# A change to a kernel

A Trainium2 kernel in raw Bass. Each change is traced through the code before it is run; then its result is given, and at the end why.

## The inputs

From the reference program:

~~~python
kernel_name = 'mk_decoder_preln_d1_seqx_r4_4040d3'
~~~

The reference program's inputs, by name, type and shape:

~~~text
x: float32 [16, 128, 256]
ctx_1024: float32 [16, 128, 256]
L0_attn_w_q: float32 [256, 256]
L0_attn_w_k: float32 [256, 256]
L0_attn_w_v: float32 [256, 256]
L0_xattn_Wq: float32 [8, 128, 256]
L0_xattn_bq: float32 [8, 128]
L0_xattn_Wk: float32 [8, 128, 256]
L0_xattn_bk: float32 [8, 128]
L0_xattn_Wv: float32 [8, 128, 256]
L0_xattn_bv: float32 [8, 128]
L0_xattn_Wc: float32 [256, 1024]
L0_xattn_bc: float32 [256]
L0_ffn_rw1: float32 [256, 256]
L0_ffn_rb1: float32 [256]
L0_ffn_rw2: float32 [256, 8]
L0_ffn_rb2: float32 [8]
L0_ffn_ew1: float32 [8, 256, 512]
L0_ffn_eb1: float32 [8, 512]
L0_ffn_ew2: float32 [8, 512, 256]
L0_ffn_eb2: float32 [8, 256]
~~~

## The kernel

This version passes the check below. Parts that the changes do not touch are left out, as marked.

~~~python
from contextlib import ExitStack
import numpy as np
import concourse.bass as bass
from concourse import mybir
F32 = mybir.dt.float32
F16 = mybir.dt.float16
BF16 = mybir.dt.bfloat16
U32 = mybir.dt.uint32
ALU = mybir.AluOpType
ACT = mybir.ActivationFunctionType
AX = mybir.AxisListType.X
P = 128
B, L, D = 16, 128, 256
GB = 4
G = B // GB
TOK = GB * L
KC = D // P
# ... lines 18 to 20 left out
E, HID = 8, 512
EPS = 1e-5
NEG = -1e30
# ... lines 24 to 37 left out
def attention_phase(nc, shared, dram, debug_out=None):
# ... lines 39 to 42 left out
    ident, iota8 = cols["ident"], cols["iota8"]
    with ExitStack() as ctx:
        def sb(name, shape, dt=F32):
            return ctx.enter_context(nc.sbuf_tensor(name, shape, dt))
        def bank(name):
            return ctx.enter_context(nc.psum_tensor(name, [P, 512], F32))
        def sem(name):
            return ctx.enter_context(nc.semaphore(name))
# ... lines 51 to 61 left out
        cst = sb("cst", [P, 2 * P + 5 * P])
        cosT = cst[:, 0:P]
        sinT = cst[:, P:2 * P]
        masks = sb("masks", [P, 5, P], BF16)
        identb = sb("identb", [P, P], BF16)
# ... lines 67 to 72 left out
        xTh, xTl, cTh, cTl = (room.take(KC, TOK) for _ in range(4))
        nh, nl, cl = (room.take(GB, D) for _ in range(3))
# ... lines 75 to 82 left out
        mx2, nm2, sum2, inv2 = (sb(n, [P, 2, 4]) for n in ("mx2", "nm2", "sum2", "inv2"))
        oT = sb("oT", [P, 2, H, P])
        x1, x2 = sb("x1", [P, GB, D]), sb("x2", [P, GB, D])
# ... lines 86 to 96 left out
        wvf = v2[:, 2:4, :]
        r1f = x2[:, 0:2, :]
        wqf = qT[:, 0:4, :].rearrange("p a b -> p (a b)").rearrange("p (c n) -> p c n", c=KC)
        tpA, tpB, pj0, pj1, sc0, sc1, ov, op = (
            bank(n) for n in ("tpA", "tpB", "pj0", "pj1", "sc0", "sc1", "ov", "op"))
        pj, sc = (pj0, pj1), (sc0, sc1)
        tpA_full, tpA_free = sem("tpA_full"), sem("tpA_free")
        tpB_full, tpB_free = sem("tpB_full"), sem("tpB_free")
        pj_full, pj_free = (sem("pj0_full"), sem("pj1_full")), (sem("pj0_free"), sem("pj1_free"))
        sc_full, sc_free = (sem("sc0_full"), sem("sc1_full")), (sem("sc0_free"), sem("sc1_free"))
        ov_full, ov_free = sem("ov_full"), sem("ov_free")
        op_full, op_free = sem("op_full"), sem("op_free")
        TPA, TPB, PJ, SC, OV, OP = 8, 7, 14, (8, 6), 10, 6
        LAST = (SC[0] * G - 3, SC[1] * G - 2)
        const_in, w1_in, wk_in, wv_in, wq_in = (sem(n) for n in ("const_in", "w1_in", "wk_in", "wv_in", "wq_in"))
        wc_in, r_in, xg_in, cg_in, table_in, bc_in = (
            sem(n) for n in ("wc_in", "r_in", "xg_in", "cg_in", "table_in", "bc_in"))
        ready, nhalf_set = sem("ready"), sem("nhalf_set")
        w1_hi, w1_lo, w2_hi, w2_lo, r1_hi, r1_lo = (
            sem(n) for n in ("w1_hi", "w1_lo", "w2_hi", "w2_lo", "r1_hi", "r1_lo"))
        ln = {k: {s: sem(f"ln{k}_{s}") for s in ("stats", "aggr", "var", "pow", "rstd", "xn", "hi", "lo")}
              for k in (1, 2, 3)}
        c_hi, c_lo = sem("c_hi"), sem("c_lo")
        rope_add = sem("rope_add")
        max1, neg1, inv1_done, x1_bias = (
            sem(n) for n in ("max1", "neg1", "inv1_done", "x1_bias"))
        max2, neg2, inv2_done, norm2, x2_done = (
            sem(n) for n in ("max2", "neg2", "inv2_done", "norm2", "x2_done"))
        base_done, r_tanh, r_xb, r_hid = (sem(n) for n in ("base_done", "r_tanh", "r_xb", "r_hid"))
        lg_done, top8, top8i, gdiff, gexp, gsum, gate1, gate2, ixf_done, hot, wrow, wrow2 = (
            sem(n) for n in ("lg_done", "top8", "top8i", "gdiff", "gexp", "gsum", "gate1", "gate2",
                             "ixf_done", "hot", "wrow", "wrow2"))
        kept, dbg, waited = sem("kept"), sem("dbg"), sem("waited")
# ... lines 130 to 134 left out
        def _(sp):
# ... lines 136 to 141 left out
            sp.dma_start(cst[:], consts).then_inc(table_in, 16)
            sp.dma_start(bias[:], xbias).then_inc(table_in, 16)
            sp.dma_start(wvf, w2a[:, :, 1024:2048]).then_inc(wv_in, 16)
            sp.dma_start(wqf, w2a[:, :, 2048:3072]).then_inc(wq_in, 16)
# ... lines 146 to 151 left out
            with sp.Fori(1, G) as g:
# ... lines 153 to 165 left out
            if debug_out is not None:
# ... lines 167 to 170 left out
        def _(pool):
            pool.memset(nhalf[:], -0.5).then_inc(nhalf_set, 1)
            pool.wait_ge(nhalf_set, 1)
            def power(k, n):
                pool.wait_ge(ln[k]["var"], n + 1)
                pool.tensor_tensor(rstd[:], veps[:], nhalf[:], ALU.pow).then_inc(ln[k]["pow"], 1)
            def front(g, r=None):
                for i, dst in enumerate((qr, kr)):
                    pool.wait_ge(pj_free[0], PJ * g + i + 1)
                    pool.wait_ge(pj_free[1], PJ * g + i + 1)
                    if r is not None:
                        pool.wait_ge(max1, g)
# ... lines 183 to 197 stand in the diff
                                     (TPA * g + 4, TPB * g + 3)[n % 2] + (n - 2) // 2 + 1)
                    pool.wait_ge(inv2_done, 8 * g + n + 1)
                    pool.tensor_tensor(pn2[:, n % 2], p2[:, n % 2],
                                       inv2[:, n % 2, :].unsqueeze(2).to_broadcast([P, 4, P]), ALU.mult)\
                        .then_inc(norm2, 1)
            power(1, 0)
            pool.wait_ge(bc_in, 16)
            front(0)
            with pool.Fori(0, G - 1) as g:
# ... lines 207 to 209 left out
            power(3, G - 1)
        @block.scalar
        def _(act):
            copy = lambda out, in_, scale=1.0: act.activation(out, in_, ACT.Copy, scale=scale)
            def high(k, n, dst):
                act.wait_ge(ln[k]["xn"], n + 1)
                copy(dst, xn[:]).then_inc(ln[k]["hi"], 1)
            def early(g):
                act.wait_ge(tpA_full, TPA * (g - 1) + 4)
# ... lines 219 to 229 stand in the diff
                    act.wait_ge(pj_full[s], PJ * g + 2 + 4 * kind + j // 2 + 1)
                    if kind == 1:
                        h0 = 512 * (j % 2)
                        copy(v2[:, j // 2, h0:h0 + 512], pj[s][:], DOWN).then_inc(pj_free[s], 1)
                    else:
                        out, b = ((kT, H + j), None, (qT, j))[kind]
                        act.activation(out[:, j, :], pj[s][:], ACT.Identity, bias=bias[:, b:b + 1],
                                       scale=DOWN).then_inc(pj_free[s], 1)
# ... lines 238 to 248 left out
            def weights_high(i, q, src):
                act.wait_ge(q, 16)
                copy(w2h[:, :, 1024 * i:1024 * i + 1024], src, UP).then_inc(w2_hi, 1)
            def front(g, r=None):
                for i, (bank_, full, free, use) in enumerate(((ov, ov_full, ov_free, OV * g), (op, op_full, op_free, OP * g))):
                    act.wait_ge(full, use + 1)
# ... lines 255 to 272 stand in the diff
                    act.wait_ge(sc_full[0], SC[0] * r + 7)
                    copy(rTh[:], sc0[:].bitcast(F16)).then_inc(sc_free[0], 1)
                project(g, 1, range(4))
                if r is not None:
                    act.wait_ge(rope_add, 2 * g + 2)
                    router(r, SC[0] * r + 6, SC[1] * r + 4)
                else:
# ... lines 280 to 287 stand in the diff
                    gate_exp(r)
# ... lines 289 to 296 stand in the diff
                    act.wait_ge(neg2, 8 * g + n + 1)
                    for i in range(4):
                        last = act.activation(p2[:, s, i, :], sc[s][:, i * P:(i + 1) * P], ACT.Exp,
                                              bias=nm2[:, s, i:i + 1], scale=1.0,
# ... lines 301 to 314 stand in the diff
                back(g, True)
                front(g + 1, g)
            back(G - 1, False)
            for i in range(4):
                act.wait_ge(up_in[i], 16)
                copy(up_h[:, 2 * i:2 * i + 2].rearrange("p e c n -> p e (c n)"), up_f[:, 2 * i:2 * i + 2, :],
# ... lines 321 to 323 left out
            copy(rTh[:], sc0[:].bitcast(F16)).then_inc(sc_free[0], 1)
# ... lines 325 to 327 left out
        def _(dve):
            def norm(k, n, src):
                for b in range(GB):
                    last = dve.bn_stats(stats[:, b, :], src[:, b, :])
                last.then_inc(ln[k]["stats"], 1)
                dve.wait_ge(ln[k]["stats"], n + 1)
                dve.sem_inc(waited, 1)
                for b in range(GB):
                    last = dve.bn_aggr(mv[:, b, :], stats[:, b, :])
                last.then_inc(ln[k]["aggr"], 1)
                dve.wait_ge(ln[k]["aggr"], n + 1)
                dve.tensor_scalar(veps[:], mv[:, :, 1], EPS, None, ALU.add).then_inc(ln[k]["var"], 1)
            def normed(k, n, src):
                dve.wait_ge(ln[k]["pow"], n + 1)
                dve.tensor_scalar(rstd_up[:], rstd[:], UP, None, ALU.mult).then_inc(ln[k]["rstd"], 1)
                dve.wait_ge(ln[k]["rstd"], n + 1)
                for b in range(GB):
                    last = dve.tensor_scalar(xn[:, b, :], src[:, b, :], mv[:, b, 0:1], rstd_up[:, b:b + 1],
                                             ALU.subtract, ALU.mult)
                last.then_inc(ln[k]["xn"], 1)
            def low(k, n, hi, dst):
                dve.wait_ge(ln[k]["xn"], n + 1)
                dve.wait_ge(ln[k]["hi"], n + 1)
                dve.tensor_tensor(dst, xn[:], hi, ALU.subtract).then_inc(ln[k]["lo"], 1)
            def context_low(g):
                dve.wait_ge(c_hi, g + 1)
                dve.scalar_tensor_tensor(out=cl[:], in0=cg[:], scalar=UP, in1=ch[:], op0=ALU.mult,
                                         op1=ALU.subtract).then_inc(c_lo, 1)
            def early(g, part):
                if part == 0:
                    dve.wait_ge(xg_in, 16 * (g + 1))
                    norm(1, g, xg)
                elif part == 1:
                    normed(1, g, xg)
                else:
                    dve.wait_ge(tpB_full, TPB * (g - 1) + 3)
                    low(1, g, nh[:], nl[:])
                    context_low(g)
            def turned(g, part):
                dve.wait_ge(tpB_full, TPB * g + 1 + part)
                dve.tensor_copy((xTl, cTl)[part][:], tpB[:].bitcast(F16)).then_inc(tpB_free, 1)
            def weights_low2(i, src):
                dve.wait_ge(w2_hi, i + 1)
                dve.scalar_tensor_tensor(out=w2l[:, :, 1024 * i:1024 * i + 1024], in0=src, scalar=UP,
                                         in1=w2h[:, :, 1024 * i:1024 * i + 1024], op0=ALU.mult,
                                         op1=ALU.subtract).then_inc(w2_lo, 1)
            def weights_low(i):
                dve.wait_ge(up_hi, i + 1)
                dve.scalar_tensor_tensor(out=up_l[:, 2 * i:2 * i + 2].rearrange("p e c n -> p e (c n)"),
                                         in0=up_f[:, 2 * i:2 * i + 2, :], scalar=UP,
                                         in1=up_h[:, 2 * i:2 * i + 2].rearrange("p e c n -> p e (c n)"),
                                         op0=ALU.mult, op1=ALU.subtract).then_inc(up_lo, 1)
            def rows_low(r):
                normed(3, r, x2)
                dve.wait_ge(ln[3]["xn"], r + 1)
                dve.scalar_tensor_tensor(out=base[:, bass.ds(r * GB, GB), :], in0=xn[:], scalar=1.0 / UP, in1=x2[:],
                                         op0=ALU.mult, op1=ALU.add).then_inc(base_done, 1)
                low(3, r, row[:, :, 0:D], row[:, :, D:2 * D])
            def router_turned(r, u1):
                dve.wait_ge(sc_full[1], u1 + 1)
                dve.tensor_copy(rTl[:], sc1[:].bitcast(F16)).then_inc(sc_free[1], 1)
            def router(r, u0, u1):
                for m in range(KC):
                    dve.wait_ge(r_tanh, KC * r + m + 1)
                    dve.tensor_scalar(xb[:, m, :], sc[m][:], DOWN, rb1s[:, m:m + 1], ALU.mult, ALU.add)\
                        .then_inc(sc_free[m], 1)
                    dve.wait_ge(sc_free[m], (u0, u1)[m] + 2)
                    dve.scalar_tensor_tensor(out=xb[:, m, :], in0=th[:, m, :], scalar=1.0, in1=xb[:, m, :],
                                             op0=ALU.add, op1=ALU.mult).then_inc(r_hid, 1)
            def choose(r, u0):
                dve.wait_ge(sc_full[0], u0 + 3)
                dve.scalar_tensor_tensor(out=lg[:], in0=sc0[:, 0:GB * E].rearrange("p (b e) -> p b e", b=GB),
                                         scalar=0.5, in1=rb2s[:].unsqueeze(1).to_broadcast([P, GB, E]),
                                         op0=ALU.mult, op1=ALU.add).then_inc(sc_free[0], 1)
                dve.wait_ge(sc_free[0], u0 + 3)
# ... lines 403 to 412 left out
                iob = iota8.unsqueeze(1).to_broadcast([P, GB, E])
# ... lines 414 to 417 left out
                dve.tensor_tensor(m1[:], iob, ixf[:, :, 0:1].to_broadcast([P, GB, E]), ALU.is_equal)
                dve.tensor_tensor(m2[:], iob, ixf[:, :, 1:2].to_broadcast([P, GB, E]), ALU.is_equal).then_inc(hot, 1)
                dve.wait_ge(gexp, r + 1)
                dve.tensor_scalar(gs[:], ge[:], 1.0, None, ALU.add).then_inc(gsum, 1)
                dve.wait_ge(gsum, r + 1)
                dve.reciprocal(g1[:], gs[:]).then_inc(gate1, 1)
                dve.wait_ge(gate1, r + 1)
                dve.tensor_tensor(g2[:], ge[:], g1[:], ALU.mult).then_inc(gate2, 1)
# ... lines 426 to 428 left out
                dve.tensor_tensor(m1[:], m1[:], g1[:].unsqueeze(2).to_broadcast([P, GB, E]), ALU.mult)
                dve.tensor_tensor(m2[:], m2[:], g2[:].unsqueeze(2).to_broadcast([P, GB, E]), ALU.mult)\
                    .then_inc(wrow, 1)
                dve.wait_ge(wrow, r + 1)
                dve.tensor_tensor(wcols, m1[:], m2[:], ALU.add).then_inc(wrow2, 1)
            def front(g, r=None):
                cosb = cosT.unsqueeze(1).to_broadcast([P, GB, P])
                sinb = sinT.unsqueeze(1).to_broadcast([P, GB, P])
                for i in range(2):
                    if r is not None or i:
                        dve.wait_ge(rope_add, 2 * g + i)
                    for half in range(2):
                        dve.wait_ge(pj_full[half], PJ * g + i + 1)
                        src = pj[half][:].rearrange("p (b t) -> p b t", b=GB)
                        dve.tensor_tensor(rope[:, 3 * half].rearrange("p (b t) -> p b t", b=GB), src, cosb, ALU.mult)
# ... lines 444 to 454 stand in the diff
                dve.wait_ge(max1, g + 1)
                dve.tensor_scalar(nm1[:], mx1[:], -ATTN_SCALE, None, ALU.mult).then_inc(neg1, 1)
                dve.wait_ge(sc_free[0], s1)
                dve.reciprocal(inv1[:], sum1[:]).then_inc(inv1_done, 1)
                if r is not None:
                    router_turned(r, SC[1] * r + 4)
                else:
                    weights_low2(2, wqf)
                dve.wait_ge(inv1_done, g + 1)
                for i, (bank_, full, free, use) in enumerate(((ov, ov_full, ov_free, OV * g), (op, op_full, op_free, OP * g))):
                    dve.wait_ge(full, use + 2)
                    for b in (2 * i, 2 * i + 1):
                        last = dve.scalar_tensor_tensor(out=x1[:, b, :], in0=bank_[:, (b % 2) * D:(b % 2 + 1) * D],
                                                        scalar=inv1[:, b:b + 1], in1=xg[:, b, :],
                                                        op0=ALU.mult, op1=ALU.add)
# ... lines 470 to 472 left out
                norm(2, g, x1)
                normed(2, g, x1)
                if r is not None:
                    router(r, SC[0] * r + 6, SC[1] * r + 4)
                else:
                    dve.wait_ge(r1_hi, 1)
                    dve.scalar_tensor_tensor(out=r1l[:], in0=r1f, scalar=UP, in1=r1h[:], op0=ALU.mult,
                                             op1=ALU.subtract).then_inc(r1_lo, 1)
                low(2, g, nh[:], nl[:])
                dve.wait_ge(tpB_full, TPB * g + 3)
                dve.tensor_copy(xTl[:], tpB[:].bitcast(F16)).then_inc(tpB_free, 1)
# ... lines 484 to 490 stand in the diff
                        dve.tensor_reduce(mx2[:, s, :], sc[s][:].rearrange("p (b t) -> p b t", b=4), AX, ALU.max)\
                            .then_inc(max2, 1)
                        dve.wait_ge(max2, 8 * g + n + 1)
                        dve.tensor_scalar(nm2[:, s, :], mx2[:, s, :], -1.0, None, ALU.mult).then_inc(neg2, 1)
                    if n == 0:
                        for j in (6, 7):
# ... lines 497 to 508 stand in the diff
                        dve.wait_ge(full, ((TPA * g + 4), (TPB * g + 3))[m % 2] + m // 2 + 1)
                        if m >= 2:
                            dve.wait_ge(ov_full, OV * g + 2 + m - 1)
                        dve.tensor_copy(pT2[:, m % 2].rearrange("p a b -> p (a b)"), src[:]).then_inc(free, 1)
                    if 3 <= n < 11:
# ... lines 514 to 518 left out
                        dve.tensor_tensor(oT[:, (m // 2) % 2, hh:hh + 4, :],
                                          ov[:].rearrange("p (b t) -> p b t", b=4),
                                          bias[:, 2 * H + hh:2 * H + hh + 4].unsqueeze(2).to_broadcast([P, 4, P]),
                                          ALU.add).then_inc(ov_free, 1)
                    if n >= 6 and n % 2 == 0:
                        b = (n - 6) // 2
                        if b == 0:
# ... lines 526 to 533 stand in the diff
                        weights_low(0)
                dve.wait_ge(op_free, OP * (g + 1))
            dve.wait_ge(xg_in, 16)
            norm(1, 0, xg)
# ... lines 538 to 554 stand in the diff
                front(g + 1, g)
            back(G - 1, False)
            norm(3, G - 1, x2)
            rows_low(G - 1)
# ... lines 559 to 565 left out
        def _(pe):
            def transposes(bankA, bankB, hi, lo, fullA, fullB):
                for dst, src, full in ((bankA, hi, fullA), (bankB, lo, fullB)):
                    view = dst[:].bitcast(F16)
# ... lines 570 to 579 left out
            def turn_tokens(g, after=True):
                pe.wait_ge(ln[1]["hi"], g + 1)
                pe.wait_ge(ln[1]["lo"], g + 1)
                if after:
                    pe.wait_ge(tpA_free, TPA * g)
                    pe.wait_ge(tpB_free, TPB * g)
                transposes(tpA, tpB, lambda b, c: nh[:, b, c * P:(c + 1) * P],
                           lambda b, c: nl[:, b, c * P:(c + 1) * P], tpA_full, tpB_full)
            def turn_context(g):
                pe.wait_ge(tpA_free, TPA * g + 1)
# ... lines 590 to 592 left out
                transposes(tpA, tpB, lambda b, c: ch[:, b, c * P:(c + 1) * P],
                           lambda b, c: cl[:, b, c * P:(c + 1) * P], tpA_full, tpB_full)
            def project(g, kind, js):
                for j in js:
                    pe.wait_ge(pj_free[j % 2], PJ * g + 2 + 4 * kind + j // 2)
                    if kind == 1:
                        b, n0 = j // 2, 1024 + 512 * (j % 2)
                        last = three(pj[j % 2][:],
                                     lambda c: cTh[:, c, b * P:(b + 1) * P], lambda c: cTl[:, c, b * P:(b + 1) * P],
                                     lambda c: w2h[:, c, n0:n0 + 512], lambda c: w2l[:, c, n0:n0 + 512])
                    else:
                        n0 = 1024 * kind + P * j
                        src = (cTh, cTl) if kind == 0 else (xTh, xTl)
                        last = three(pj[j % 2][:],
                                     lambda c: w2h[:, c, n0:n0 + P], lambda c: w2l[:, c, n0:n0 + P],
                                     lambda c: src[0][:, c, :], lambda c: src[1][:, c, :])
                    last.then_inc(pj_full[j % 2], 1)
            def turn_rows(r, u0, u1):
                pe.wait_ge(ln[3]["hi"], r + 1)
                pe.wait_ge(ln[3]["lo"], r + 1)
                pe.wait_ge(sc_free[0], u0)
                pe.wait_ge(sc_free[1], u1)
                transposes(sc0, sc1, lambda b, c: row[:, b, c * P:(c + 1) * P],
                           lambda b, c: row[:, b, D + c * P:D + (c + 1) * P], sc_full[0], sc_full[1])
            def router_hidden(r, u0, u1):
                pe.wait_ge(sc_free[0], u0 + 1)
                pe.wait_ge(sc_free[1], u1 + 1)
# ... lines 620 to 622 left out
            def logits(r, u0):
                pe.wait_ge(r_hid, KC * (r + 1))
                pe.wait_ge(sc_free[0], u0 + 2)
# ... lines 626 to 630 left out
            def front(g, r=None):
                pe.wait_ge(tpA_free, TPA * g + 1)
                pe.wait_ge(tpB_free, TPB * g + 1)
                for i in range(4):
# ... lines 635 to 638 left out
                    three(pj[i % 2][:], lambda c: w1h[:, c, i * P:(i + 1) * P], lambda c: w1l[:, c, i * P:(i + 1) * P],
                          lambda c: xTh[:, c, :], lambda c: xTl[:, c, :]).then_inc(pj_full[i % 2], 1)
# ... lines 641 to 652 left out
                pe.wait_ge(tpA_free, TPA * g + 2)
# ... lines 654 to 656 left out
                if r is None:
                    pe.wait_ge(ready, 2)
                else:
                    pe.wait_ge(sc_free[0], SC[0] * r + 5)
# ... lines 661 to 671 left out
                else:
                    pe.wait_ge(sc_free[0], 1)
                for b in range(GB):
                    last = pe.transpose(tpA[:, b * P:(b + 1) * P], p1[:, b, :], ident)
                last.then_inc(tpA_full, 1)
# ... lines 677 to 680 left out
                pe.wait_ge(tpA_free, TPA * g + 3)
# ... lines 682 to 697 left out
            def back(g, more):
                pe.wait_ge(tpA_free, TPA * g + 4)
                pe.wait_ge(tpB_free, TPB * g + 3)
                project(g, 2, range(6))
                for n in range(8 + 4):
                    if n < 8:
                        s, b, h0 = n % 2, n // 2, 4 * (n % 2)
                        t = slice(b * P, (b + 1) * P)
                        if n != 1:
                            pe.wait_ge(sc_free[s], (SC[0] * g + 1, SC[1] * g)[s] + n // 2)
# ... lines 708 to 718 left out
                    if 2 <= n < 10:
# ... lines 720 to 722 left out
                        pe.wait_ge(norm2, 8 * g + m + 1)
# ... lines 724 to 727 left out
                    if 3 <= n < 11:
                        m = n - 3
                        b, h0 = m // 2, 4 * (m % 2)
                        free, use = ((tpA_free, TPA * g + 4), (tpB_free, TPB * g + 3))[m % 2]
# ... lines 732 to 738 left out
                    if n == 10 and more:
# ... lines 740 to 748 left out
                if more:
                    turn_context(g + 1)
            pe.wait_ge(ready, 1)
# ... lines 752 to 761 left out
            with pe.Fori(0, G - 1) as g:
                back(g, True)
                front(g + 1, g)
            back(G - 1, False)
            turn_rows(G - 1, *LAST)
# ... lines 767 to 773 stand in the diff
CONSTS = (("before", P), ("iota_p", P), ("iota_t", TILES), ("steps", B), ("less", E * E), ("token", B), ("iota8", E),
          ("ident", P))
def expert_phase(nc, shared, dram, out):
# ... lines 777 to 779 left out
    before, iota_p, iota_t, steps, less, token, iota8 = (cols[k] for k, _ in CONSTS[:7])
    with ExitStack() as ctx:
        def sb(name, shape, dt=F32):
            return ctx.enter_context(nc.sbuf_tensor(name, shape, dt))
        def bank(name):
            return ctx.enter_context(nc.psum_tensor(name, [P, 512], F32))
        def sem(name):
            return ctx.enter_context(nc.semaphore(name))
        down = sb("down", [P, E, MC, D])
        b1 = sb("b1", [P, E * MC])
        b2f, b2h, b2l = sb("b2f", [2, E * D]), sb("b2h", [2, E * D], F16), sb("b2l", [2, E * D], F16)
        ones2 = sb("ones2", [2, P], F16)
        hot = sb("hot", [P, 2, B, E])
        both = sb("both", [P, B, E], F16)
        beforeh, onesh = sb("beforeh", [P, P], F16), sb("onesh", [P, P], F16)
        iotah = sb("iotah", [P, P], F16)
        over = sb("over", [P, E, B])
        ntiles, mixed, first, last_t, first_s = (sb("ntiles", [P, E]), sb("mixed", [P, E, E]), sb("first", [P, E]),
                                                 sb("last_t", [P, E]), sb("first_s", [P, E]))
        count = sb("count", [P, E])
# ... lines 800 to 808 stand in the diff
        below, texp = sb("below", [P, TILES, E]), sb("texp", [P, TILES])
        texp_i = sb("texp_i", [P, TILES], mybir.dt.int32)
        got = [sb(f"got{s}", [P, RW], U32) for s in range(SLOTS)]
        xt = [sb(f"xt{s}", [P, 4, P], F16) for s in range(SLOTS)]
# ... lines 813 to 816 left out
        rank = bank("rank")
        table = bank("table")
        tp = rank
# ... lines 820 to 826 stand in the diff
        gathered = [sem(f"gathered{s}") for s in range(SLOTS)]
        scattered = [sem(f"scattered{s}") for s in range(SLOTS)]
        tp_full, tp_free = sem("tp_full"), sem("tp_free")
        h_full, silu_done = sem("h_full"), sem("silu_done")
        y_full, y_free = sem("y_full"), sem("y_free")
        z_in, out_done = [sem(f"z_in{g}") for g in range(G)], sem("out_done")
        summed, fin_done = sem("summed"), sem("fin_done")
# ... lines 834 to 837 left out
        def _(sp):
# ... lines 839 to 841 left out
            sp.wait_ge(b2_lo, 1)
            sp.dma_start(b2h[1:2, :], b2l[1:2, :]).then_inc(b2_lo_in, 16)
            for s in range(SLOTS):
                sp.wait_ge(scattered[s], 16 * (TILES // SLOTS))
# ... lines 846 to 852 left out
        def _(pool):
            def gather(t):
                s = t % SLOTS
                if t >= SLOTS:
                    pool.wait_ge(tp_free, t - SLOTS + 1)
                pool.indirect_dma_start(got[s][:], None, rows,
                                        bass.IndirectOffsetOnAxis(src_row[:, t:t + 1], 0),
# ... lines 860 to 868 stand in the diff
            pool.wait_ge(idx_done, 1)
            for t in range(TILES):
                gather(t)
                if t >= SLOTS:
                    scatter(t - SLOTS)
            for t in range(TILES - SLOTS, TILES):
                scatter(t)
        @block.scalar
        def _(act):
            act.wait_ge(small_in, 32)
            act.activation(b2f[:], b2f[:], ACT.Copy, scale=UP).then_inc(b2_up, 1)
            act.wait_ge(b2_up, 1)
            act.activation(b2h[:], b2f[:], ACT.Copy).then_inc(b2_hi, 1)
            act.preload_act_table(ACT.Silu)
            act.wait_ge(texp_done, 1)
            with act.Fori(0, TILES // SLOTS) as i:
# ... lines 885 to 891 left out
            for s in range(SLOTS):
                act.wait_ge(scattered[s], 16 * (TILES // SLOTS))
# ... lines 894 to 899 left out
        def _(dve):
            step = [0]
            def done(ins):
                step[0] += 1
                ins.then_inc(chain, 1)
                dve.wait_ge(chain, step[0])
# ... lines 906 to 908 left out
            for k in range(2):
                ins = dve.tensor_tensor(hot[:, k], iota8.unsqueeze(1).to_broadcast([P, B, E]),
                                        eidx[:, :, k:k + 1].to_broadcast([P, B, E]), ALU.is_equal)
            done(ins)
            done(dve.tensor_tensor(both[:], hot[:, 0], hot[:, 1], ALU.add))
            dve.memset(ones2[:], 1.0 / UP)
            dve.tensor_copy(iotah[:], iota_p)
            for k in range(2):
                ins = dve.tensor_scalar(signed[:, k, :], token, 1.0 - 2.0 * k, None, ALU.mult)
            done(ins)
            dve.wait_ge(rank_full, 1)
            done(dve.tensor_copy(count[:], rank[:, B * E:(B + 1) * E]))
            done(dve.tensor_tensor(over[:], count[:].unsqueeze(2).to_broadcast([P, E, B]),
                                   steps.unsqueeze(1).to_broadcast([P, E, B]), ALU.is_gt))
            done(dve.tensor_reduce(ntiles[:], over[:], AX, ALU.add))
            done(dve.tensor_tensor(mixed[:], ntiles[:].unsqueeze(1).to_broadcast([P, E, E]),
                                   less.rearrange("p (a b) -> p a b", a=E), ALU.mult))
            done(dve.tensor_reduce(first[:], mixed[:], AX, ALU.add))
            done(dve.tensor_scalar(first_s[:], first[:], float(P), None, ALU.mult))
            done(dve.tensor_tensor(place[:], rank[:, 0:B * E].rearrange("p (b e) -> p b e", b=B),
                                   first_s[:].unsqueeze(1).to_broadcast([P, B, E]), ALU.add))
            done(dve.tensor_tensor(placed[:].rearrange("p k b e -> p k (b e)"),
                                   hot[:].rearrange("p k b e -> p k (b e)"),
                                   place[:].rearrange("p b e -> p (b e)").unsqueeze(1).to_broadcast([P, 2, B * E]),
                                   ALU.mult))
            done(dve.tensor_reduce(slot[:], placed[:].rearrange("p k b e -> p (k b) e"), AX, ALU.add))
            done(dve.tensor_copy(sloti[:], slot[:]))
            dve.tensor_scalar(ti[:], sloti[:], 7, None, ALU.arith_shift_right)
            done(dve.tensor_scalar(ri[:], sloti[:], P - 1, None, ALU.bitwise_and))
            dve.tensor_copy(tf[:], ti[:])
# ... lines 939 to 949 stand in the diff
            done(dve.tensor_reduce(texp[:], below[:], AX, ALU.add))
# ... lines 951 to 965 stand in the diff
                dve.tensor_copy(xt[s][:].rearrange("p a b -> p (a b)"), tp[:].bitcast(F16)[:, 0:4 * P])
                if after:
                    dve.wait_ge(y_free, t - SLOTS + 2)
                dve.tensor_copy(gate[s][:], got[s][:].bitcast(F32)[:, bass.ds(e + D, 1)]).then_inc(tp_free, 1)
            def weigh(t, s, n, after=True):
# ... lines 971 to 973 left out
                dve.tensor_scalar(ys[s][:], yb[s][:, 0:D], gate[s][:], None, ALU.mult).then_inc(y_free, 1)
# ... lines 975 to 979 left out
            with dve.Fori(1, TILES // SLOTS - 1) as i:
# ... lines 981 to 984 left out
            t = TILES - SLOTS
            take(t + 2, 2)
            for s in range(SLOTS):
                weigh(t + s, s, TILES // SLOTS - 1)
            for g in range(G):
                b = slice(g * GB, (g + 1) * GB)
                dve.wait_ge(z_in[g], 32)
                dve.tensor_tensor(z[:, 0, b], z[:, 0, b], z[:, 1, b], ALU.add).then_inc(summed, 1)
                dve.wait_ge(summed, g + 1)
                dve.tensor_tensor(z[:, 0, b], z[:, 0, b], base[:, b, :], ALU.add).then_inc(fin_done, 1)
        @block.tensor
        def _(pe):
# ... lines 997 to 999 left out
            for b in range(B):
                n = B - b
                ins = pe.matmul(rank[:, (b + 1) * E:(B + 1) * E].rearrange("p (n e) -> p n e", n=n), onesh[:],
# ... lines 1003 to 1013 stand in the diff
                pe.wait_ge(tp_free, t)
                g = got[s][:].bitcast(F16)
                v = tp[:].bitcast(F16)
                for j in range(4):
                    ins = pe.transpose(v[:, j * P:(j + 1) * P], g[:, j * P:(j + 1) * P], identh[:])
                ins.then_inc(tp_full, 1)
            def hidden(t, s):
                e = pe.value_load(texp_i[0:1, bass.ds(t, 1)], min_val=0, max_val=E - 1)
                pe.wait_ge(tp_free, t + 1)
                for m in range(MC):
                    k = 0
                    for c in range(KC):
                        for w, x in ((up_h, c), (up_h, KC + c), (up_l, c)):
                            lhs = w[:, bass.ds(e, 1), c, m * P:(m + 1) * P].rearrange("p a n -> p (a n)")
                            ins = pe.matmul(hb[s][:, m * P:(m + 1) * P], lhs, xt[s][:, x, :],
                                            start=(k == 0), stop=(k == 3 * KC - 1))
                            k += 1
                ins.then_inc(h_full, 1)
                return e
            def outer(t, s, e, first):
                pe.wait_ge(silu_done, t + 1)
                if not first:
                    pe.wait_ge(y_free, t - SLOTS + 2)
                for m in range(MC):
                    pe.matmul(yb[s][:, 0:D], hT[s][:, m, :],
                              down[:, bass.ds(e, 1), m, :].rearrange("p a n -> p (a n)"), start=(m == 0), stop=False)
                ins = pe.matmul(yb[s][:, 0:D], ones2[:], b2h[:, bass.ds(e * D, D)], start=False, stop=True)
                ins.then_inc(y_full, 1)
            turn(0, 0, 1)
            pe.wait_ge(up_hi, 4)
            pe.wait_ge(up_lo, 4)
            pe.wait_ge(down_in, 16)
            pe.wait_ge(b2_lo_in, 16)
            e0 = hidden(0, 0)
            turn(1, 1, 1)
            e1 = hidden(1, 1)
            turn(2, 2, 1)
            outer(0, 0, e0, True)
# ... lines 1052 to 1075 stand in the diff
    row = lambda v: np.tile(np.asarray(v, f), (P, 1))
    data["ew1"] = n["L0_ffn_ew1"].reshape(E, KC, P, HID).transpose(2, 0, 1, 3).reshape(P, E, KC * HID)
    data["eb1"] = n["L0_ffn_eb1"].reshape(E, MC, P).transpose(2, 0, 1).reshape(P, E * MC)
    data["ew2"] = n["L0_ffn_ew2"].reshape(E, MC, P, D).transpose(2, 0, 1, 3).reshape(P, E * MC * D)
    data["eb2"] = n["L0_ffn_eb2"]
    data["disp"] = np.concatenate([
        (p[:, None] < p[None, :]).astype(f), row(p), row(np.arange(TILES)), row(P * np.arange(B)),
        row((np.arange(E)[None, :] < np.arange(E)[:, None]).reshape(-1)),
        (np.arange(B)[None, :] + B * p[:, None] + 1).astype(f), row(np.arange(E)), np.eye(P, dtype=f)], axis=1)
def build(nc, a, out):
    shared = {"rows": nc.dram_tensor("rows", [B * L, ROW // 2], U32, kind="Internal").ap(),
              "picked": nc.dram_tensor("picked", [2 * B * L, D], F32, kind="Internal").ap()}
    with ExitStack() as ctx:
        for name, shape, dt in (("base", [P, B, D], F32), ("eidx", [P, B, 2], F32),
                                ("dc", [P, sum(n for _, n in CONSTS)], F32), ("identh", [P, P], F16),
                                ("up_f", [P, E, KC * HID], F32), ("up_h", [P, E, KC, HID], F16),
                                ("up_l", [P, E, KC, HID], F16)):
# ... lines 1093 to 1103 left out
def shape_constants(np):
    f = np.float32
    i = np.arange(D // 2, dtype=f)
    theta = np.power(f(10000.0), (f(-2.0) * (i - f(1.0)) / f(D)).astype(f)).astype(f)
# ... lines 1108 to 1110 left out
    masks = [np.where(k <= q, 0.0, NEG)]
# ... lines 1112 to 1148 left out
~~~

## The check

Each version is built for the chip and then run in the instruction-level simulator with its race detector on. The run must end, and the outputs must be finite and agree with the reference within bounds. A version can fail by a data race, a semaphore race, a deadlock, NaN or inf, wrong values, a read of memory that it has not written, or a refusal by the build. The simulator fills memory that was never written with NaN and refuses most reads of bytes that still belong to an earlier tile. The race detector takes semaphore waits and drains, with what follows from them, as order. Queue order serves between TensorE's matmuls and transposes, except in the row-tile case below; on another engine it does not order a compute instruction's write after an earlier compute instruction's read, whatever the distance. It also counts as data races, when nothing orders them, two engines on one PSUM bank and 32-partition quadrant, reads included; two matmuls from different row tiles of one tiling mode into one bank and quadrant; and two Pool instructions in which different Q7 cores both read or both write the same 16 partitions, the cores being counted from each operand's start partition. A wait on an engine's compute instruction covers its earlier compute instructions. Most reads of SBUF or PSUM bytes last written under another tensor's name are refused, padding included.

## Change 1, to the kernel above

~~~diff
--- before.py
+++ after.py
@@ -183,15 +183,15 @@
                     pool.tensor_tensor(dst[:, 0, :], rope[:, 0, :], rope[:, 2, :], ALU.add)
                     pool.tensor_tensor(dst[:, 1, :], rope[:, 3, :], rope[:, 1, :], ALU.subtract)\
                         .then_inc(rope_add, 1)
-                if r is not None:
-                    power(3, r)
+                    if i == 0 and r is not None:
+                        power(3, r)
                 power(2, g)
                 pool.wait_ge(ln[2]["xn"], g + 1)
                 pool.tensor_tensor(x1[:], x1[:], bcs[:].unsqueeze(1).to_broadcast([P, GB, D]), ALU.add)\
                     .then_inc(x1_bias, 1)
             def back(g, more):
                 for n in range(8):
-                    if n == 4 and more:
+                    if n == 6 and more:
                         power(1, g + 1)
                     if n >= 2:
                         pool.wait_ge((tpA_full, tpB_full)[n % 2],
@@ -219,11 +219,9 @@
                 high(1, g, nh[:])
                 act.wait_ge(cg_in, 16 * (g + 1))
                 copy(ch[:], cg[:], UP).then_inc(c_hi, 1)
-            def turned(g):
-                act.wait_ge(tpA_full, TPA * g + 1)
-                copy(xTh[:], tpA[:].bitcast(F16)).then_inc(tpA_free, 1)
-                act.wait_ge(tpA_full, TPA * g + 2)
-                copy(cTh[:], tpA[:].bitcast(F16)).then_inc(tpA_free, 1)
+            def turned(g, part):
+                act.wait_ge(tpA_full, TPA * g + 1 + part)
+                copy((xTh, cTh)[part][:], tpA[:].bitcast(F16)).then_inc(tpA_free, 1)
             def project(g, kind, js):
                 for j in js:
                     s = j % 2
@@ -255,18 +253,18 @@
                     copy(v1[:, 2 * i:2 * i + 2, :], bank_[:], DOWN).then_inc(free, 1)
                 if r is None:
                     weights_high(1, wv_in, wvf)
-                project(g, 0, range(3))
+                project(g, 0, range(2))
                 if r is not None:
                     rows_high(r)
-                project(g, 0, range(3, 4))
+                project(g, 0, range(2, 4))
+                if r is None:
+                    weights_high(2, wq_in, wqf)
                 act.wait_ge(neg1, g + 1)
                 for b in range(GB):
                     last = act.activation(p1[:, b, :], sc0[:, b * P:(b + 1) * P], ACT.Exp,
                                           bias=nm1[:, b:b + 1], scale=ATTN_SCALE, accum_out=sum1[:, b:b + 1])
                 last.then_inc(sc_free[0], 1)
                 project(g, 0, range(4, 8))
-                if r is None:
-                    weights_high(2, wq_in, wqf)
                 act.wait_ge(tpA_full, TPA * g + 3)
                 copy(pT1[:], tpA[:]).then_inc(tpA_free, 1)
                 if r is not None:
@@ -280,8 +278,9 @@
                     act.wait_ge(r_in, 64)
                     copy(r1h[:], r1f, UP).then_inc(r1_hi, 1)
                     copy(rb1half[:], rb1s[:], 0.5).then_inc(r1_hi, 1)
+                    project(g, 1, range(4, 6))
                 high(2, g, nh[:])
-                project(g, 1, range(4, 8))
+                project(g, 1, range(4 if r is not None else 6, 8))
                 act.wait_ge(tpA_full, TPA * g + 4)
                 copy(xTh[:], tpA[:].bitcast(F16)).then_inc(tpA_free, 1)
                 if r is not None:
@@ -289,8 +288,6 @@
             def back(g, more):
                 project(g, 2, range(6))
                 for n in range(8):
-                    if n == 5 and more:
-                        early(g + 1)
                     s = n % 2
                     if n >= 2:
                         act.wait_ge(norm2, 8 * g + n - 1)
@@ -301,14 +298,17 @@
                                               accum_out=sum2[:, s, i:i + 1])
                     last.then_inc(sc_free[s], 1)
                 if more:
-                    turned(g + 1)
+                    early(g + 1)
+                    turned(g + 1, 0)
+                    turned(g + 1, 1)
             act.wait_ge(w1_in, 16)
             copy(w1h, w1f, UP).then_inc(w1_hi, 1)
             high(1, 0, nh[:])
             act.wait_ge(cg_in, 16)
             copy(ch[:], cg[:], UP).then_inc(c_hi, 1)
+            turned(0, 0)
             weights_high(0, wk_in, wkf)
-            turned(0)
+            turned(0, 1)
             front(0)
             act.wait_ge(r1_hi, 2)
             with act.Fori(0, G - 1) as g:
@@ -444,11 +444,18 @@
                         last = dve.tensor_tensor(rope[:, 1 + half].rearrange("p (b t) -> p b t", b=GB),
                                                  src, sinb, ALU.mult)
                         last.then_inc(pj_free[half], 1)
-                if r is not None:
-                    norm(3, r, x2)
+                    if i == 0:
+                        if r is None:
+                            turned(0, 1)
+                            dve.tensor_copy(identb[:], ident)
+                            dve.tensor_copy(masks[:], cst[:, 2 * P:7 * P].rearrange("p (m k) -> p m k", m=5))\
+                                .then_inc(ready, 1)
+                        else:
+                            norm(3, r, x2)
+                if r is None:
+                    weights_low2(1, wvf)
+                else:
                     rows_low(r)
-                else:
-                    weights_low2(1, wvf)
                 s1 = 1 if r is None else SC[0] * r + 6
                 dve.wait_ge(sc_full[0], s1)
                 dve.tensor_reduce(mx1[:], sc0[:].rearrange("p (b t) -> p b t", b=GB), AX, ALU.max).then_inc(max1, 1)
@@ -484,7 +491,15 @@
                 if r is not None:
                     choose(r, SC[0] * r + 6)
             def back(g, more):
+                def sums(n):
+                    s = n % 2
+                    dve.wait_ge(sc_free[s], (SC[0] * g + 1, SC[1] * g)[s] + n // 2 + 1)
+                    if n >= 2:
+                        dve.wait_ge(norm2, 8 * g + n - 1)
+                    dve.reciprocal(inv2[:, s, :], sum2[:, s, :]).then_inc(inv2_done, 1)
                 for n in range(8 + 5):
+                    if n == 1:
+                        sums(0)
                     if n < 8:
                         s = n % 2
                         dve.wait_ge(sc_full[s], (SC[0] * g + 1, SC[1] * g)[s] + n // 2 + 1)
@@ -497,12 +512,8 @@
                             dve.wait_ge(pj_full[j % 2], PJ * (g + 1))
                             dve.tensor_scalar(qT[:, j, :], pj[j % 2][:], DOWN, bias[:, j:j + 1],
                                               ALU.mult, ALU.add).then_inc(pj_free[j % 2], 1)
-                    if 1 <= n <= 8:
-                        s = (n - 1) % 2
-                        dve.wait_ge(sc_free[s], (SC[0] * g + 1, SC[1] * g)[s] + (n - 1) // 2 + 1)
-                        if n >= 3:
-                            dve.wait_ge(norm2, 8 * g + n - 2)
-                        dve.reciprocal(inv2[:, s, :], sum2[:, s, :]).then_inc(inv2_done, 1)
+                    if 2 <= n <= 8:
+                        sums(n - 1)
                     if 2 <= n < 10:
                         m = n - 2
                         full, free, src = ((tpA_full, tpA_free, tpA), (tpB_full, tpB_free, tpB))[m % 2]
@@ -526,8 +537,8 @@
                             dve.wait_ge(x1_bias, g + 1)
                         dve.wait_ge(op_full, OP * g + 2 + b + 1)
                         dve.tensor_tensor(x2[:, b, :], op[:, 0:D], x1[:, b, :], ALU.add).then_inc(op_free, 1)
-                    if more and n in (3, 5, 8):
-                        early(g + 1, (3, 5, 8).index(n))
+                    if more and n in (5, 7, 9):
+                        early(g + 1, (n - 5) // 2)
                     if more and n in (10, 12):
                         turned(g + 1, (n - 10) // 2)
                     if n == 10 and not more:
@@ -538,17 +549,14 @@
             dve.wait_ge(const_in, 16)
             dve.tensor_copy(identh[:], ident).then_inc(ready, 1)
             normed(1, 0, xg)
+            low(1, 0, nh[:], nl[:])
             dve.wait_ge(w1_hi, 1)
             dve.scalar_tensor_tensor(out=w1l[:], in0=w1f, scalar=UP, in1=w1h[:], op0=ALU.mult,
                                      op1=ALU.subtract).then_inc(w1_lo, 1)
-            low(1, 0, nh[:], nl[:])
+            turned(0, 0)
             context_low(0)
-            turned(0, 0)
             weights_low2(0, wkf)
-            turned(0, 1)
             dve.wait_ge(table_in, 32)
-            dve.tensor_copy(identb[:], ident)
-            dve.tensor_copy(masks[:], cst[:, 2 * P:7 * P].rearrange("p (m k) -> p m k", m=5)).then_inc(ready, 1)
             front(0)
             with dve.Fori(0, G - 1) as g:
                 back(g, True)
@@ -767,7 +775,9 @@
             router_hidden(G - 1, *LAST)
             logits(G - 1, LAST[0])
 SLOTS = 3
+STEPS = 6
 TILES = (B * L * 2 + E * (P - 1)) // P
+assert TILES % SLOTS == 0 and (TILES - SLOTS) % STEPS == 0
 SKIP = 8192
 MC = HID // P
 RW = ROW // 2
@@ -800,9 +810,9 @@
         place, placed = sb("place", [P, B, E]), sb("placed", [P, 2, B, E])
         slot, sloti = sb("slot", [P, 2 * B]), sb("sloti", [P, 2 * B], mybir.dt.int32)
         ti, ri = sb("ti", [P, 2 * B], mybir.dt.int32), sb("ri", [P, 2 * B], mybir.dt.int32)
-        tf, rf = sb("tf", [P, 2 * B], F16), sb("rf", [P, 2 * B])
+        tf, rf = sb("tf", [P, 2 * B], F16), sb("rf", [P, 2 * B], F16)
         hot_r = sb("hot_r", [P, 2 * B, P], F16)
-        hot_t = sb("hot_t", [P, 2 * B, TILES], F16)
+        hot_t, pay = sb("hot_t", [P, 2 * B, TILES]), sb("pay", [P, 2 * B, TILES], F16)
         signed = sb("signed", [P, 2, B])
         inv, mag, size, isneg, iszero, dsum = (sb(n, [P, TILES]) for n in ("inv", "mag", "size", "isneg", "iszero", "dsum"))
         src_row, dst_row = sb("src_row", [P, TILES], U32), sb("dst_row", [P, TILES], U32)
@@ -820,7 +830,8 @@
         hb = [bank(f"h{s}") for s in range(SLOTS)]
         yb = [table, bank("y1"), bank("y2")]
         (down_in, small_in, b2_lo_in) = (sem(n) for n in ("down_in", "small_in", "b2_lo_in"))
-        b2_up, b2_hi, b2_lo, hot_t_done = (sem(n) for n in ("b2_up", "b2_hi", "b2_lo", "hot_t_done"))
+        b2_up, b2_hi, b2_lo, hot_t_done, pay_done, dst_done = (
+            sem(n) for n in ("b2_up", "b2_hi", "b2_lo", "hot_t_done", "pay_done", "dst_done"))
         row_ones = sem("row_ones")
         chain = sem("chain")
         rank_full, table_full, idx_done, texp_done = (sem(n) for n in ("rank_full", "table_full", "idx_done", "texp_done"))
@@ -860,9 +871,14 @@
                                         bounds_check=B * L - 1, oob_is_err=False).then_inc(gathered[s], 16)
             def scatter(t):
                 s = t % SLOTS
+                if t == 0:
+                    pool.wait_ge(dst_done, 1)
                 pool.wait_ge(y_free, t + 2)
                 pool.indirect_dma_start(picked, bass.IndirectOffsetOnAxis(dst_row[:, t:t + 1], 0), ys[s][:], None,
                                         bounds_check=2 * B * L - 1, oob_is_err=False).then_inc(scattered[s], 16)
+            pool.wait_ge(hot_t_done, 1)
+            pool.tensor_tensor(pay[:], hot_t[:], signed[:].rearrange("p k b -> p (k b)").unsqueeze(2)
+                               .to_broadcast([P, 2 * B, TILES]), ALU.mult).then_inc(pay_done, 1)
             pool.wait_ge(b2_hi, 1)
             pool.tensor_tensor(b2l[:], b2f[:], b2h[:], ALU.subtract).then_inc(b2_lo, 1)
             pool.wait_ge(row_out, 16 * G + 16)
@@ -939,11 +955,14 @@
             done(dve.tensor_copy(rf[:], ri[:]))
             dve.tensor_tensor(hot_t[:], iotah[:, 0:TILES].unsqueeze(1).to_broadcast([P, 2 * B, TILES]),
                               tf[:].unsqueeze(2).to_broadcast([P, 2 * B, TILES]), ALU.is_equal).then_inc(hot_t_done, 1)
-            for q in range(2 * B):
-                ins = dve.tensor_scalar(hot_r[:, q, :], iotah[:], rf[:, q:q + 1],
-                                        signed[:].rearrange("p k b -> p (k b)")[:, q:q + 1], ALU.is_equal, ALU.mult)
-                if q % 8 == 7:
-                    ins.then_inc(row_ones, 1)
+            for q in range(0, 2 * B, 8):
+                dve.tensor_tensor(hot_r[:, q:q + 8, :], iotah[:].unsqueeze(1).to_broadcast([P, 8, P]),
+                                  rf[:, q:q + 8].unsqueeze(2).to_broadcast([P, 8, P]), ALU.is_equal)\
+                    .then_inc(row_ones, 1)
+            dve.wait_ge(table_full, 1)
+            done(dve.tensor_copy(inv[:], table[:, 0:TILES]))
+            done(dve.scalar_tensor_tensor(out=mag[:], in0=inv[:], scalar=-1.0, in1=inv[:], op0=ALU.mult, op1=ALU.max))
+            dve.tensor_scalar(src_row[:], mag[:], -1.0, 0.0, ALU.add, ALU.max).then_inc(idx_done, 1)
             done(dve.tensor_tensor(last_t[:], first[:], ntiles[:], ALU.add))
             done(dve.tensor_tensor(below[:], last_t[:].unsqueeze(1).to_broadcast([P, TILES, E]),
                                    iota_t.unsqueeze(2).to_broadcast([P, TILES, E]), ALU.is_le))
@@ -951,15 +970,11 @@
             done(dve.tensor_scalar(texp[:], texp[:], float(E - 1), None, ALU.min))
             done(dve.tensor_copy(texp_i[:], texp[:]))
             dve.sem_inc(texp_done, 1)
-            dve.wait_ge(table_full, 1)
-            done(dve.tensor_copy(inv[:], table[:, 0:TILES]))
-            done(dve.scalar_tensor_tensor(out=mag[:], in0=inv[:], scalar=-1.0, in1=inv[:], op0=ALU.mult, op1=ALU.max))
             dve.tensor_scalar(size[:], mag[:], -1.0, None, ALU.add)
             dve.tensor_scalar(isneg[:], inv[:], 0.0, float(B * L), ALU.is_lt, ALU.mult)
             done(dve.tensor_scalar(iszero[:], inv[:], 0.0, float(SKIP), ALU.is_equal, ALU.mult))
-            dve.tensor_scalar(src_row[:], size[:], 0.0, None, ALU.max)
             done(dve.tensor_tensor(dsum[:], size[:], isneg[:], ALU.add))
-            dve.tensor_tensor(dst_row[:], dsum[:], iszero[:], ALU.add).then_inc(idx_done, 1)
+            dve.tensor_tensor(dst_row[:], dsum[:], iszero[:], ALU.add).then_inc(dst_done, 1)
             def take(t, s, after=True):
                 e = dve.value_load(texp_i[0:1, bass.ds(t, 1)], min_val=0, max_val=E - 1)
                 dve.wait_ge(tp_full, t + 1)
@@ -1003,11 +1018,11 @@
                                 both[:, b:b + 1, :].to_broadcast([P, n, E]), start=False, stop=True,
                                 skip_group_check=True)
             ins.then_inc(rank_full, 1)
-            pe.wait_ge(hot_t_done, 1)
+            pe.wait_ge(pay_done, 1)
             for q in range(2 * B):
                 if q % 8 == 0:
                     pe.wait_ge(row_ones, q // 8 + 1)
-                ins = pe.matmul(table[:, 0:TILES], hot_r[:, q, :], hot_t[:, q, :], start=(q == 0), stop=(q == 2 * B - 1))
+                ins = pe.matmul(table[:, 0:TILES], hot_r[:, q, :], pay[:, q, :], start=(q == 0), stop=(q == 2 * B - 1))
             ins.then_inc(table_full, 1)
             def turn(t, s, n):
                 pe.wait_ge(gathered[s], 16 * n)
@@ -1052,24 +1067,23 @@
             e2 = hidden(2, 2)
             turn(3, 0, 2)
             outer(1, 1, e1, True)
-            with pe.Fori(1, TILES // SLOTS - 1) as i:
-                t = i * SLOTS
+            with pe.Fori(0, (TILES - SLOTS) // STEPS - 1) as i:
+                t = i * STEPS + SLOTS
                 ep = pe.value_load(texp_i[0:1, bass.ds(t - 1, 1)], min_val=0, max_val=E - 1)
-                for s in range(SLOTS):
-                    e = hidden(t + s, s)
-                    turn(t + s + 1, (s + 1) % SLOTS, i + 1 if s < 2 else i + 2)
+                for s in range(STEPS):
+                    e = hidden(t + s, s % SLOTS)
+                    turn(t + s + 1, (s + 1) % SLOTS, i * (STEPS // SLOTS) + 2 + (s + 1) // SLOTS)
                     outer(t + s - 1, (s + 2) % SLOTS, ep, False)
                     ep = e
-            t = TILES - SLOTS
-            n = TILES // SLOTS
+            t = TILES - STEPS
             ep = pe.value_load(texp_i[0:1, t - 1:t], min_val=0, max_val=E - 1)
-            for s in range(SLOTS):
-                e = hidden(t + s, s)
-                if s < 2:
-                    turn(t + s + 1, s + 1, n)
+            for s in range(STEPS):
+                e = hidden(t + s, s % SLOTS)
+                if s < STEPS - 1:
+                    turn(t + s + 1, (s + 1) % SLOTS, (t + s + 1) // SLOTS + 1)
                 outer(t + s - 1, (s + 2) % SLOTS, ep, False)
                 ep = e
-            outer(t + 2, 2, ep, False)
+            outer(TILES - 1, (TILES - 1) % SLOTS, ep, False)
 def extra_data(np, n, data):
     f = np.float32
     p = np.arange(P)
~~~

### Trace

1. Hunks in order.
 - Pool `front`/`back`: `power(3, r)` moves to `i == 0`; `power(1, g+1)` moves from n=4 to n=6 (rstd, veps).
 - ACT `turned`: split by part (xTh, cTh, tpA).
 - ACT `front`: the rows, wq and v projections are reordered (pj, w2h, v2). ACT `back`: `early` comes after the n loop. ACT start: `turned(0, 0)` comes before `weights_high(0, …)`.
 - DVE `front`: `turned(0, 1)`, identb, masks or `norm(3)` sit after rope i=0.
 - DVE `back`: `sums`, with `sums(0)` at the head of n=1; `early` moves to n=5, 7, 9. DVE start: `low` comes earlier.
 - Expert: STEPS; rf F16, hot_t F32, new pay; new pay_done, dst_done; Pool writes pay and waits dst_done; hot_r in blocks of 8; src_row and idx_done move ahead of texp; dst_row gets dst_done.
 - PE: pay_done in place of hot_t_done; loops of six tiles.

2. Pool `power(3, r)` after i=0: can it block? It waits ln3 var, which DVE's `norm(3, r, x2)` gives right after its i=0 products. Between those, DVE waits only on its own stats and aggr. DVE then needs rope_add 2g+1, already issued by Pool before `power`. `power(2, g)` overwrites rstd only after ln2 var, which DVE issues after `normed(3)`. The order closes.

3. Pool `power(1, g+1)` at n=6 against DVE `early(…, 1)` at n=7. Pool finishes n=5 on inv2_done 8g+6 (DVE n=6) and on tpB_full for m=3 (PE n=5). Var comes from DVE n=5. DVE at n=7 first does `sums(6)` (norm2 8g+5, Pool n=4) and the pT2 copy of m=5, which needs norm2 8g+6 from Pool n=5. All of these precede Pool's `power`, so there is no cycle.

4. `sums(0)` at n=1 waits for ACT's exp n=0, which needs neg2 8g+1, given in DVE n=0. It does not need DVE's n=1 work. For n≥2 the wait `8 * g + n - 1` equals the former one under n → n−1. ACT's exp n=2 rewrites sum2 slot 0 only after norm2 8g+1, hence after inv2_done.

5. ACT `early` after n=7 against DVE `low` at n=9. ACT needs neg2 8g+8 (DVE n=7) and xn (DVE n=7), then gives hi. DVE n=8 `sums(7)` needs ACT's exp n=7, before `early`. DVE n=9 waits hi and gives lo; PE n=10 turns the tokens; DVE's `turned` is at n=10. This closes. xn is rewritten by `normed(3)` after `turned` has waited tpB_full, so the reads by `low` are covered.

6. Startup: `turned(0, 0)` on DVE waits tpB_full 1, which needs identh, hi and lo, all issued earlier. `turned(0, 1)` waits for the context transposes. Those need c_hi and c_lo, both issued before, and the first tpA/tpB frees. PE's i=2, 3 need only DVE i=0. `ready` reaches 2 at masks, after table_in 32. The startup PE lines are left out; either placing of `turn_context(0)` around the four products is satisfied. The aliases of w1f and wkf are left out too.

7. `weights_high(2, …)` earlier still follows index 1, so w2_hi keeps its order. For `project(g, 1, range(4, 6))` before `high`: is wvf (v2[:,2:4]) overwritten while `weights_low2(1, wvf)` reads it? The kind 1 product reads w2l columns 1024–2047, which that instruction writes. PE's wait for it is in left-out lines, and the product needs it from j=0 on.

8. Numbers in the expert part. token is at most 15+16·127+1 = 2048, exact in F16 with either sign; rf is at most 127. Row one-hots times signed tile one-hots give the same table. hot_t 32·39·4 = 4992 bytes plus pay 2496 replace 2496; rf saves 64, so growth is 4928 bytes. Left-out tensors prevent a full sum. Pool's operands are all SBUF. It waits hot_t_done, which covers the earlier `signed`, and PE waits pay_done. row_ones still reaches 4.

9. PE loop. TILES = 5112//128 = 39, and 36 is divisible by 6. i runs 0..4, with t = 3, 9, 15, 21, 27. For i=0, s=0: `turn(4, 1, 2)`, and tile 4 is slot 1's second gather. i=2, s=2: tile 18, slot 0, n=7 = 18//3+1. Tail t=33: tile 34, slot 1, n=12; the last is `outer(38, 2)`. Counts agree. More `value_load` calls are traced; the Trainium skill does not say how many registers that takes.

10. The index move. `src_row` now depends on table, inv and mag only, and carries `idx_done`. `last_t`, `below`, `texp`, `texp_i` and `texp_done` follow it. dst_row is later still, and Pool waits `dst_done` before its first scatter, so that reader is closed. Who else relied on idx_done coming after texp_i?

11. ACT waits `texp_done, 1`. DVE's `take` reads texp_i behind its own chain wait. PE reads it in `hidden`: `e = pe.value_load(texp_i[0:1, bass.ds(t, 1)], …)`, before `pe.wait_ge(tp_free, t + 1)`. What precedes the first one on PE?
 - `turn(0, 0, 1)`: gathered[0] ≥ 16 and tp_free ≥ 0. gathered comes from Pool's gather after `pool.wait_ge(idx_done, 1)`, and idx_done is now the src_row instruction, before texp_i.
 - up_hi and up_lo come from the attention phase. down_in is a load.
 - b2_lo_in follows b2_lo, from Pool after pay_done and b2_hi; neither follows texp_i.

12. Could another edge close it? Pool's dst_done wait is only in `scatter(0)`, issued after gather(3), which itself waits tp_free 1. DVE's take(0) would order texp_i through tp_free 1, but PE waits for that after the load. PE's left-out lines 997–999 stand before the rank products; texp needs rank_full, so a texp_done wait there would block for ever, also in the passing code. Formerly texp_i preceded idx_done on DVE, so the gather chain carried the order; the change cuts it. The Trainium skill's architecture page says that each engine has its own instruction stream and that engines synchronize only through semaphores, so the likely lead of DVE in time is no order.

13. Forecast. The attention reorderings close where printed, and the tile counts agree. PE's first load of texp_i has no semaphore path from DVE's write of it on any schedule, so the race detector should report unordered accesses to texp_i. In time, the gather probably lets the write land first, which makes a stale or unwritten read less likely as the first report. Register pressure at build is the lesser risk.

Verdict before the run: it fails with a data race (chance of passing: 10 in 100).

### Result

The version failed with a data race.

~~~text
RaceCondition: Single-core race (core 0)
READ(texp_i) without proper synchronization with prior op WRITE(texp_i) which is DVE instruction #592, but this READ is only synchronized with DVE instructions through #587.
Prior Instruction I-3047 : DVE TensorCopy wait:S[chain]>=21 out=[dt.int32@texp_i_set:[[39, 128], [1, 39]]] in=[dt.float32@texp_set:[[39, 128], [1, 39]]]  update:S[chain]++1
Current Instruction I-3366 :  PE TensorLoad wait:S[b2_lo_in]>=16 out=[R[PE_tmp_load_texp_i_3365]] in=[dt.int32@texp_i_set:[[39, 1], [1, 1]]] 
~~~

## Trying a fix

Step 11 found this: the PE TensorLoad I-3366 of `texp_i` is ordered only through DVE #587, while the write is DVE #592 (I-3047). PE needs `texp_done` before `e0 = hidden(0, 0)`; waiting there keeps the early `idx_done` and orders all later PE loads.

~~~diff
--- before.py
+++ after.py
@@ -1060,4 +1060,5 @@
             pe.wait_ge(down_in, 16)
             pe.wait_ge(b2_lo_in, 16)
+            pe.wait_ge(texp_done, 1)
             e0 = hidden(0, 0)
             turn(1, 1, 1)
~~~

DVE raises `texp_done` after its chain wait on the `texp_i` copy, so every PE load follows the write. DVE needs only `rank_full` and `table_full` from PE, both given earlier, so the wait cannot close a cycle. The count stays 1 and no space is added. The run reached the expert part; the remaining risk is a later fault in the six-tile loop or in `dst_row`, whose printed waits and counts agree. Chance of passing: 89 in 100.

The patched version passed the check.

The run confirms that this wait closes the race and that no second fault stood behind it; the patched version was not run on a chip. The patch cures the fault and adds only the order that the data needs: PE's first `hidden` may not begin until the expert table is written. The early `idx_done` stays. The wait could also stand before `turn(0, 0, 1)`, but would then hold those transposes too.

## Why change 1 failed

The deciding rule, that engines synchronize only through semaphores, is from the Trainium skill's architecture page. Before the change, the increment that released Pool's gathers sat behind the expert table on DVE, and so ordered PE's load through `gathered[0]`.

On a chip nothing holds PE's load back either, so a stale expert index is possible; the gather and loads likely hide it in most runs. That was not run.

The trace in hindsight. The forecast was right. Steps 11 and 12 decided it: the first listed what precedes PE's first load, the second ruled out the scatter, `tp_free` and the left-out PE lines. Steps 6 and 7 rested on left-out PE lines, step 8's space total on left-out tensors. The patched version differs by one wait, so its pass settles these under the check: the startup order, the `weights_high` move, space, the registers doubted in step 9 and the attention reorderings, taken together.

To carry over. When a semaphore increment is moved earlier on its engine, list every consumer ordered through it, including those reached by a chain such as DVE to Pool gather to PE, and check that some wait, direct or through another chain, still orders each write now behind the increment before its first read.
